# A change to a kernel

A Trainium2 kernel in raw Bass. Each change is traced through the code before it is run; then its result is given, and at the end why.

## The inputs

From the reference program:

~~~python
kernel_name = 'mk_decoder_postln_d4_seqx_r4_60b82e'
~~~

The reference program's inputs, by name, type and shape:

~~~text
x: float32 [8, 100, 256]
ctx_1024: float32 [8, 361, 256]
mask_SxS_bc0: bool [100, 100]
mask_Bx1xSxS2_ik0: int32 [8, 1, 100, 361]
L0_attn_Wq: float32 [256, 256]
L0_attn_Wk: float32 [256, 256]
L0_attn_Wv: float32 [256, 256]
L0_attn_Wo: float32 [256, 256]
L0_xattn_Wq: float32 [256, 256]
L0_xattn_bq: float32 [256]
L0_xattn_Wk: float32 [256, 256]
L0_xattn_bk: float32 [256]
L0_xattn_Wv: float32 [256, 256]
L0_xattn_bv: float32 [256]
L0_xattn_Wp: float32 [256, 256]
L0_xattn_bp: float32 [256]
L0_ffn_weight: float32 [256, 256]
L0_ffn_ln_gamma: float32 [256]
L0_ffn_ln_beta: float32 [256]
L1_attn_w_in: float32 [1024, 256]
L1_attn_w_conv: float32 [512, 1, 4]
L1_attn_w_xproj: float32 [96, 512]
L1_attn_w_dt: float32 [512, 64]
L1_attn_b_dt: float32 [512]
L1_attn_A_log: float32 [512, 16]
L1_attn_D: float32 [512]
L1_attn_w_out: float32 [256, 512]
L1_xattn_Wq: float32 [256, 1024]
L1_xattn_bq: float32 [1024]
L1_xattn_Wk: float32 [256, 1024]
L1_xattn_bk: float32 [1024]
L1_xattn_Wv: float32 [256, 1024]
L1_xattn_bv: float32 [1024]
L1_xattn_Wo: float32 [1024, 256]
L1_xattn_bo: float32 [256]
L1_ffn_wq: float32 [256, 256]
L1_ffn_wk: float32 [256, 256]
L1_ffn_wv: float32 [256, 256]
L1_ffn_wp: float32 [256, 256]
L1_ffn_wo: float32 [256, 256]
L1_ffn_ln1_g: float32 [256]
L1_ffn_ln1_b: float32 [256]
L1_ffn_ln2_g: float32 [256]
L1_ffn_ln2_b: float32 [256]
L1_ffn_sel_w: float32 [256, 32]
L1_ffn_keys: float32 [32, 256, 128]
L1_ffn_values: float32 [32, 128, 256]
L2_attn_norm_w: float32 [256]
L2_attn_Wq: float32 [256, 256]
L2_attn_Wk: float32 [256, 256]
L2_attn_Wv: float32 [256, 256]
L2_attn_Wbeta: float32 [8, 256]
L2_attn_bbeta: float32 [8]
L2_attn_Wig: float32 [8, 256]
L2_attn_big: float32 [8]
L2_attn_Wog: float32 [8, 256]
L2_attn_bog: float32 [8]
L2_attn_Wout: float32 [256, 256]
L2_attn_bout: float32 [256]
L2_xattn_Wq: float32 [256, 256]
L2_xattn_Wk: float32 [256, 256]
L2_xattn_Wv: float32 [256, 256]
L2_xattn_hist_W: float32 [256, 512]
L2_xattn_hist_b: float32 [512]
L2_xattn_hist_ln_g: float32 [512]
L2_xattn_hist_ln_b: float32 [512]
L2_xattn_ctx_W1: float32 [512, 128]
L2_xattn_ctx_b1: float32 [128]
L2_xattn_ctx_W2: float32 [128, 1]
L2_xattn_ctx_b2: float32 [1]
L2_xattn_kg_W1: float32 [512, 256]
L2_xattn_kg_b1: float32 [256]
L2_xattn_kg_ln_g: float32 [256]
L2_xattn_kg_ln_b: float32 [256]
L2_xattn_kg_W2: float32 [256, 144]
L2_xattn_kg_b2: float32 [144]
L2_xattn_proj_W: float32 [256, 256]
L2_xattn_proj_b: float32 [256]
L2_ffn_gate_w: float32 [15, 256]
L2_ffn_fc1_w: float32 [15, 512, 256]
L2_ffn_fc1_b: float32 [15, 512]
L2_ffn_geglu_mult: float32 [15, 256]
L2_ffn_fc2_w: float32 [15, 256, 256]
L2_ffn_fc2_b: float32 [15, 256]
L2_ffn_s_fc1_w: float32 [1024, 256]
L2_ffn_s_fc1_b: float32 [1024]
L2_ffn_s_geglu_mult: float32 [512]
L2_ffn_s_fc2_w: float32 [256, 512]
L2_ffn_s_fc2_b: float32 [256]
L3_attn_wqk: float32 [256, 256]
L3_attn_wov: float32 [256, 256]
L3_xattn_W_q: float32 [256, 256]
L3_xattn_W_k: float32 [256, 256]
L3_xattn_W_v: float32 [256, 256]
L3_xattn_W_o: float32 [256, 256]
L3_ffn_g_shared: float32 [256]
L3_ffn_W1_s: float32 [2, 256, 1024]
L3_ffn_b1_s: float32 [2, 1024]
L3_ffn_W2_s: float32 [2, 1024, 256]
L3_ffn_b2_s: float32 [2, 256]
L3_ffn_g_routed: float32 [256]
L3_ffn_W1_r: float32 [8, 256, 1024]
L3_ffn_b1_r: float32 [8, 1024]
L3_ffn_W2_r: float32 [8, 1024, 256]
L3_ffn_b2_r: float32 [8, 256]
L3_ffn_centroids: float32 [256, 8]
~~~

## The kernel

This version passes the check below. Parts that the changes do not touch are left out, as marked.

~~~python
from collections import namedtuple
from contextlib import ExitStack, contextmanager
import numpy as np
import concourse.bass as bass
import concourse.mybir as mybir
F32 = mybir.dt.float32
F32R = mybir.dt.float32r
I32 = mybir.dt.int32
U8 = mybir.dt.uint8
ALU = mybir.AluOpType
ACT = mybir.ActivationFunctionType
AX = mybir.AxisListType
B, S, D = 8, 100, 256
KEYS = 361
P = 128
KT = D // P
TOK = B * S
KROWS = 121
# ... lines 19 to 71 left out
def norm_sum_vector(dve, st, s, y, x_b, bias, j=0):
    steps = 1 if bias is None else 2
    dve.wait_ge(s.y_ready, j + 1)
    dve.tensor_tensor(st.resid[:, j, :], y, x_b, ALU.add).then_inc(s.resid_ready, 1)
    if bias is not None:
        dve.wait_ge(s.resid_ready, j * steps + 1)
        dve.tensor_tensor(st.resid[:, j, :], st.resid[:, j, :], bias, ALU.add).then_inc(s.resid_ready, 1)
    dve.wait_ge(s.resid_ready, (j + 1) * steps)
    norm_stats_vector(dve, st, s, j)
def norm_stats_vector(dve, st, s, j=0):
# ... lines 82 to 84 left out
def normalise_vector(dve, st, s, j=0, gain=None, shift=None):
# ... lines 86 to 96 left out
def rstd_pool(pool, st, s, j=0, eps=1e-5):
# ... lines 98 to 101 left out
def store_pool(pool, st, s, x_b, j=0):
    pool.wait_ge(s.xnew_ready, j + 1)
    pool.tensor_copy(x_b, st.xnew[:, j, :]).then_inc(s.x_stored, 1)
def turn_tensor(pe, st, s, bank, j=0):
    pe.wait_ge(s.xnew_ready, j + 1)
    for k in range(KT):
        last = pe.transpose(st.ps[:, bank, k * S:(k + 1) * S], st.xnew[:, j, k * P:(k + 1) * P], st.ident[0:S, 0:S])
    last.then_inc(s.xnew_turned, 1)
def store_scalar(act, st, s, bank, xt_b, j=0):
    act.wait_ge(s.xnew_turned, j + 1)
    act.activation(xt_b, st.ps[:, bank, 0:KT * S].rearrange("p (k t) -> p k t", k=KT), ACT.Copy)
def all_batches(nc, ctx, st, name):
    def sb(n, shape):
        return ctx.enter_context(nc.sbuf_tensor(f"{name}_{n}", shape, F32))
    wide = State()
    wide.ps, wide.ident, wide.minus_half, wide.xnew = st.ps, st.ident, st.minus_half, st.X
# ... lines 118 to 128 left out
def attention(nc, st, name, heads, hd, cross, w, bias=None, plus_one=False, mask=None, mask_dram=None,
# ... lines 130 to 138 left out
    groups = heads // pg
    steps = groups * per_turn
# ... lines 141 to 171 left out
        for i, (kind, part) in enumerate(parts):
            table[-1 if j == 0 else (j - 1) * groups + i * (groups - 1) // len(parts)].append((kind, j, part))
    through = [x for n in sorted(table) for x in table[n] if x[0] not in ("o", "norm")]
    place = {x: c for c, x in enumerate(through)}
    side_bank = lambda x: 6 + place[x] % 2
    with ExitStack() as ctx:
        def sb(n, shape, dt=F32):
            return ctx.enter_context(nc.sbuf_tensor(f"{name}_{n}", shape, dt))
# ... lines 180 to 216 left out
        with turns_of(nc, B // per_turn) as turn, stage_sems(nc, sems + NORM_SEMS, looped=B > per_turn) as s, nc.Block(no_gpsimd_drain=True) as block:
# ... lines 218 to 245 left out
            def _(sp):
                for j in range(per_turn):
# ... lines 248 to 252 left out
                    if bd is not None:
                        if j >= 2:
                            sp.wait_ge(s.masked_ready, (j - 1) * groups)
# ... lines 256 to 258 left out
            def _(pool):
                def tokens(j):
                    if not whole:
                        pool.tensor_copy(xcur[:, j], xT[:, :, batch(j), :]).then_inc(s.xcur_ready, 1)
                    if cross and not whole:
                        pool.tensor_copy(ctx_cur[:, j], st.ctxT[:, batch(j), :, :]).then_inc(s.ctx_ready, 1)
# ... lines 265 to 324 left out
            def _(pe):
                def issue(x):
# ... lines 327 to 344 left out
                    elif kind == "v":
                        t, col = part
                        rows = min(krows, nk - t * krows)
# ... lines 348 to 422 left out
                for n in sorted(table):
# ... lines 424 to 429 left out
                    if conv and 0 <= n < steps - 1:
                        scores(n + 1)
                    if conv and 0 <= n - 2 < steps:
# ... lines 433 to 437 left out
            def _(act):
                def copy_out(x):
# ... lines 440 to 455 left out
                    elif kind == "v":
                        t, col = part
                        rows = min(krows, nk - t * krows)
                        step = act.activation(vals[0:rows, j % nv, t, col:col + vw], st.ps[0:rows, bank, 0:vw], ACT.Copy)
# ... lines 460 to 465 left out
                def first_taps(n):
                    j, g = divmod(n, groups)
# ... lines 468 to 476 left out
                def exponentials(n):
                    j, g = divmod(n, groups)
# ... lines 479 to 485 left out
                for n in sorted(table):
                    if conv and 0 <= n < steps:
                        first_taps(n)
                    if conv and 0 <= n - turn_lag < steps:
                        copy_probs(act, n - turn_lag)
                    if 0 <= n - lag < steps:
# ... lines 492 to 496 left out
            def _(dve):
                def copy_out(x):
# ... lines 499 to 508 left out
                    elif kind == "v":
                        t, col = part
                        rows = min(krows, nk - t * krows)
                        dve.tensor_tensor(vals[0:rows, j % nv, t, col:col + vw], st.ps[0:rows, bank, 0:vw], bias["v"][0:rows, col:col + vw],
# ... lines 513 to 520 left out
                def convolve(n):
                    j, g = divmod(n, groups)
# ... lines 523 to 541 left out
                def maxima(n):
                    j, g = divmod(n, groups)
# ... lines 544 to 547 left out
                    rows = score_tile(n)
                    if masked:
# ... lines 550 to 562 left out
                        dve.tensor_tensor(s_sb[:, n % 2], rows, m, ALU.add).then_inc(s.masked_ready, 1)
                        dve.wait_ge(s.masked_ready, n + 1)
                        rows = s_sb[:, n % 2]
                    dve.tensor_reduce(nmax[:, j, g * pg:(g + 1) * pg], rows, AX.X, ALU.max, negate=True).then_inc(s.max_ready, 1)
                def outputs(j):
# ... lines 568 to 574 left out
                    dve.wait_ge(s.values_done, (j + 1) * groups)
# ... lines 576 to 581 left out
                for n in sorted(table):
                    if conv and 0 <= n < steps:
                        mask_scores(n)
                    if not conv and 0 <= n < steps:
                        maxima(n)
                    if not conv and 0 <= n - turn_lag < steps:
                        copy_probs(dve, n - turn_lag)
                    if conv and 0 <= n - 1 < steps:
                        convolve(n - 1)
                    if conv and 0 <= n - lag < steps:
# ... lines 592 to 602 left out
def quad_attention(nc, st, name, w, bias=None, plus_one=False, rope=None, mask_dram=None):
    H, HD = 16, 16
    quads = B * QUADS
    T = 3
    rows = [min(KROWS, KEYS - t * KROWS) for t in range(T)]
    S_BANK, T_BANK, O_BANK, SIDE = 0, 4, 6, 7
    HALF = B // 2
    with ExitStack() as ctx:
        def sb(n, shape, dt=F32):
            return ctx.enter_context(nc.sbuf_tensor(f"{name}_{n}", shape, dt))
# ... lines 613 to 633 left out
        with stage_sems(nc, sems + NORM_SEMS) as s, nc.Block(no_gpsimd_drain=True) as block:
# ... lines 635 to 732 left out
            def _(pe):
                def project(x):
# ... lines 735 to 744 left out
                    elif kind == "k":
                        for k in range(KT):
                            last = pe.matmul(st.ps[:, bank, 0:KEYS], w.k[:, k, part * P:(part + 1) * P], st.ctxT[:, j, k, :],
                                             start=(k == 0), stop=(k == KT - 1))
                        last.then_inc(s.k_ready, 1)
                    else:
                        for k in range(KT):
                            last = pe.matmul(st.ps[0:rows[part], bank, 0:D], st.ctxT[:, j, k, part * KROWS:part * KROWS + rows[part]], w.v[:, k, :],
# ... lines 753 to 774 left out
                def scores(h):
                    n, a = divmod(h, 2)
                    j, u = divmod(n, QUADS)
                    m, par = divmod(u, 2)
# ... lines 779 to 796 left out
                def turn(h):
                    n, a = divmod(h, 2)
# ... lines 799 to 808 left out
                def values(n):
                    j, u = divmod(n, QUADS)
                    m, par = divmod(u, 2)
# ... lines 812 to 848 left out
            def _(act):
# ... lines 850 to 870 left out
                def exponentials(h):
                    n, a = divmod(h, 2)
# ... lines 873 to 886 left out
                def copy_turned(h):
                    n, a = divmod(h, 2)
# ... lines 889 to 905 left out
            def _(dve):
                def copy_out(x):
# ... lines 908 to 936 left out
                    elif kind == "v":
# ... lines 938 to 940 left out
                        n = rows[part]
# ... lines 942 to 955 left out
                def maxima(h):
                    n, a = divmod(h, 2)
# ... lines 958 to 976 left out
                def copy_turned(h):
                    n, a = divmod(h, 2)
# ... lines 979 to 1004 left out
                for h in range(last):
                    j, i = divmod(h, 2 * QUADS)
# ... lines 1007 to 1020 left out
def self_heads(nc, st, name, w, bias=None, mask=None, conv=None, xT=None, inner=None, between=None):
# ... lines 1022 to 1024 left out
    HALF = B // 2
    AHEAD, STAGED = 3, 3
    LOADED = B - 1
    xT = st.XT if xT is None else xT
    with ExitStack() as ctx:
        def sb(n, shape, dt=F32):
            return ctx.enter_context(nc.sbuf_tensor(f"{name}_{n}", shape, dt))
# ... lines 1032 to 1044 left out
        staged = sb("staged", [S, STAGED, H // 2, REL]) if between else None
# ... lines 1046 to 1053 left out
        with stage_sems(nc, sems + NORM_SEMS) as s, nc.Block(no_gpsimd_drain=True) as block:
# ... lines 1055 to 1092 left out
            staged_tile = lambda part, i: staged[:, part // 2 % STAGED, 4 * (part % 2) + 2 * i:4 * (part % 2) + 2 * i + 2, :].rearrange("q h r -> q (h r)")
            def wait_staged(eng, part):
                unit = part // 2
                if unit >= STAGED:
                    eng.wait_ge(bd_stored[unit % STAGED], 16 * (unit // STAGED))
            def load(sp, j):
                for unit in (2 * j, 2 * j + 1):
                    sp.wait_ge(bd_stored[unit % STAGED], 16 * (unit // STAGED + 1))
# ... lines 1101 to 1103 left out
            if between:
                @block.sync
                def _(sp):
                    for j in range(B):
                        if j >= AHEAD:
                            load(sp, j - 1)
                        for unit in (2 * j, 2 * j + 1):
                            sp.wait_ge(s.bd_first_copied, 2 * unit + 2)
                            sp.wait_ge(s.bd_second_copied, 2 * unit + 2)
                            sp.dma_start(between.rows(j)[:, (unit % 2) * (H // 2):(unit % 2 + 1) * (H // 2), :], staged[:, unit % STAGED]).then_inc(bd_stored[unit % STAGED], 16)
# ... lines 1114 to 1144 left out
            def _(pe):
# ... lines 1146 to 1175 left out
                def positions(part):
                    j, q = divmod(part, 4)
# ... lines 1178 to 1195 left out
                def scores(j):
# ... lines 1197 to 1207 left out
                    for n in range(G):
                        m, par = divmod(n, 2)
# ... lines 1210 to 1214 left out
                def convolve(g):
                    j, r = divmod(g, G)
# ... lines 1217 to 1235 left out
                def values(j):
# ... lines 1237 to 1241 left out
                    for n in range(G):
                        m, par = divmod(n, 2)
# ... lines 1244 to 1305 left out
            def _(act):
# ... lines 1307 to 1326 left out
                def exponentials(g):
                    j, r = divmod(g, G)
# ... lines 1329 to 1336 left out
                def copy_turned(g):
                    j, r = divmod(g, G)
# ... lines 1339 to 1383 left out
            def _(dve):
# ... lines 1385 to 1401 left out
                def keep(g):
                    j, r = divmod(g, G)
# ... lines 1404 to 1409 left out
                def maxima(g):
                    j, r = divmod(g, G)
# ... lines 1412 to 1427 left out
                def copy_turned(g):
                    j, r = divmod(g, G)
# ... lines 1430 to 1500 left out
def wide_heads(nc, st, name, w, bias):
    H, HD, PAIRS, T = 16, 64, 8, 3
    rows = [min(KROWS, KEYS - t * KROWS) for t in range(T)]
# ... lines 1504 to 1524 left out
    with ExitStack() as ctx:
        def sb(n, shape, dt=F32):
            return ctx.enter_context(nc.sbuf_tensor(f"{name}_{n}", shape, dt))
# ... lines 1528 to 1544 left out
        with stage_sems(nc, sems + NORM_SEMS) as s, nc.Block(no_gpsimd_drain=True) as block:
# ... lines 1546 to 1579 left out
            def _(pe):
                def on_the_side(x):
# ... lines 1582 to 1591 left out
                    elif kind == "v":
                        j, u = divmod(n, 2)
                        wide = rows[part] + 1
# ... lines 1595 to 1615 left out
                def scores(p):
                    j, m = divmod(p, PAIRS)
# ... lines 1618 to 1635 left out
                def values(p):
                    half, i = divmod(p, PER_HALF)
# ... lines 1638 to 1643 left out
                    for t in range(T):
                        for r in range(2):
                            last = pe.matmul(o_tile[HD * r:HD * (r + 1), i * S:(i + 1) * S], vals[0:rows[t], half % 2, t, i * P + r * HD:i * P + (r + 1) * HD],
                                             probsT[0:rows[t], p % 2, r, t * S:(t + 1) * S], start=(t == 0), stop=(t == T - 1), tile_position=(0, HD * r))
# ... lines 1648 to 1667 left out
            def _(act):
# ... lines 1669 to 1674 left out
                def exponentials(p):
                    j, m = divmod(p, PAIRS)
# ... lines 1677 to 1697 left out
                def cut_context(j):
                    if j >= 2:
                        act.wait_ge(s.v_ready, T * 2 * (j - 1))
                    act.activation(r(x_high[:, j % 2, :, 0:KEYS]), st.ctxT[:, j], ACT.Copy).then_inc(s.x_high_set, 1)
# ... lines 1702 to 1723 left out
            def _(dve):
                def copy_out(x):
# ... lines 1726 to 1735 left out
                    elif kind == "v":
# ... lines 1737 to 1739 left out
                        dve.tensor_copy(vals[0:rows[part], n % 2, part, :], st.ps[0:rows[part], bank, 0:VW]).then_inc(s.v_copied, 1)
# ... lines 1741 to 1764 left out
                def rest_of_context(j):
# ... lines 1766 to 1768 left out
                    dve.tensor_tensor(r(x_low[:, j % 2, :, 0:KEYS]), st.ctxT[:, j], x_high[:, j % 2, :, 0:KEYS], ALU.subtract).then_inc(s.x_low_set, 1)
# ... lines 1770 to 1793 left out
def l0_ffn(nc, st, dram):
# ... lines 1795 to 1797 left out
    with ExitStack() as ctx:
        def sb(n, shape, dt=F32):
            return ctx.enter_context(nc.sbuf_tensor(f"l0f_{n}", shape, dt))
# ... lines 1801 to 1898 left out
def l1_attn(nc, st, dram):
    DIN, NS, R, TAPS = 512, 16, 64, 4
    M = DIN // P
    HALF = TOK // 2
# ... lines 1903 to 1909 left out
    with ExitStack() as ctx:
        def sb(n, shape, dt=F32):
            return ctx.enter_context(nc.sbuf_tensor(f"l1a_{n}", shape, dt))
        hs = sb("hs", [P, M, TOK])
        gate = sb("gate", [P, M, TOK])
        xdbl = sb("xdbl", [R + 2 * NS, TOK])
        delta = sb("delta", [P, M, TOK])
        with ExitStack() as ctx2:
            def sb2(n, shape, dt=F32):
                return ctx2.enter_context(nc.sbuf_tensor(f"l1a_{n}", shape, dt))
            hpad = sb2("hpad", [P, M, B, pad + S])
            vraw, ev, lg = (sb2(n, [P, M, TOK]) for n in ("vraw", "ev", "lg"))
            er = sb2("er", [P, M, TOK])
            with stage_sems(nc, ["hpad_zero", "proj_ready", "hs_raw", "gate_done", "conv_step", "hs_done", "xdbl_ready",
# ... lines 1924 to 1932 left out
                def _(pe):
# ... lines 1934 to 1944 left out
                    for j in range(2):
                        for k in range(M):
                            last = pe.matmul(st.ps[0:R + 2 * NS, j, 0:HALF], w_xp[:, k, :], hs[:, k, j * HALF:(j + 1) * HALF],
# ... lines 1948 to 1950 left out
                    for m in range(M):
# ... lines 1952 to 1955 left out
                        for j in range(2):
                            last = pe.matmul(st.ps[:, 4 + 2 * (m % 2) + j, 0:HALF], st.w["m_dt"][0:R + 2 * NS, m * P:(m + 1) * P],
# ... lines 1958 to 1960 left out
                def _(act):
# ... lines 1962 to 1976 left out
                    act.activation(xdbl[:].rearrange("p (j t) -> p j t", j=2), st.ps[0:R + 2 * NS, 0:2, 0:HALF], ACT.Copy).then_inc(s.xdbl_done, 1)
# ... lines 1978 to 1990 left out
                @block.vector
                def _(dve):
                    for m in range(M):
                        dve.wait_ge(s.hs_raw, m + 1)
                        acc = hs[:, m, :].rearrange("p (b t) -> p b t", t=S)
                        dve.tensor_scalar(acc, hpad[:, m, :, 0:S], w_conv[:, m, 0:1], None, ALU.mult).then_inc(s.conv_step, 1)
                        for j in range(1, TAPS):
                            dve.wait_ge(s.conv_step, TAPS * m + j)
                            dve.scalar_tensor_tensor(acc, hpad[:, m, :, j:j + S], w_conv[:, m, j:j + 1], acc,
                                                     ALU.mult, ALU.add).then_inc(s.conv_step, 1)
                    for m in range(M):
                        rest = er[:, m, :]
                        dve.wait_ge(s.exp_done, m + 1)
                        dve.tensor_scalar(rest, ev[:, m, :], 1.0, 1.0, ALU.add, ALU.subtract).then_inc(s.sp_step, 1)
                        dve.wait_ge(s.sp_step, 3 * m + 1)
                        dve.tensor_tensor(rest, ev[:, m, :], rest, ALU.subtract).then_inc(s.sp_step, 1)
                        dve.wait_ge(s.sp_step, 3 * m + 2)
                        dve.wait_ge(s.v_done, m + 1)
                        dve.scalar_tensor_tensor(rest, vraw[:, m, :], 0.0, rest, ALU.max, ALU.add).then_inc(s.sp_step, 1)
                    for m in range(M):
                        dve.wait_ge(s.sp_step, 3 * m + 3)
                        dve.wait_ge(s.log_done, m + 1)
                        dve.tensor_tensor(delta[:, m, :], lg[:, m, :], er[:, m, :], ALU.add).then_inc(s.delta_done, 1)
        halves = lambda t: t[:].rearrange("p m (j t) -> p m j t", j=2)
        hs_h, gate_h, delta_h = halves(hs), halves(gate), halves(delta)
        rows_dram = nc.dram_tensor("l1a_rows_spilled", (2, NS, 2, HALF), F32).ap()
# ... lines 2017 to 2051 stand in the diff
                def _(sp):
                    for c in range(2):
                        sp.dma_start(rows_dram[:, :, c, :].rearrange("j i t -> i j t"),
                                     xdbl[R + c * NS:R + (c + 1) * NS, :].rearrange("i (j t) -> i j t", j=2)).then_inc(s.rows_stored, 16)
                    def store_key(u):
                        sp.wait_ge(s.key_copied, u + 1)
                        sp.dma_start(st.keys64[u], key_sb[:, u % STAGED, :]).then_inc(key_stored[u % STAGED], 16)
# ... lines 2059 to 2071 stand in the diff
                @block.gpsimd
                def _(pool):
                    def times_c(n):
                        g = n // M
                        pool.wait_ge(s.scan_done, n + 1)
                        if n >= DONE:
                            pool.wait_ge(s.sum_done, n - DONE + 1)
                        pool.tensor_tensor(zc[:, n % DONE, :], z(n), rows[:, g % RING, 1, :], ALU.mult).then_inc(s.zc_pool, 1)
# ... lines 2080 to 2092 stand in the diff
                        if on_pool(n):
                            times_c(n)
                @block.scalar
                def _(act):
                    def copy_key(u):
                        if u == 0:
                            act.wait_ge(st.pack_loaded[4], 16)
                        if u >= STAGED:
                            act.wait_ge(key_stored[u % STAGED], 16 * (u // STAGED))
                        act.wait_ge(s.key_ready, u + 1)
                        act.activation(key_sb[:, u % STAGED, :], key_bank(u), ACT.Identity, bias=st.w["a4bk"][:, u % 8:u % 8 + 1]).then_inc(s.key_copied, 1)
                    for n in range(steps):
                        j, i, m, g = step(n)
                        if n >= 2:
                            act.wait_ge(s.scan_done, n - 1)
# ... lines 2108 to 2116 stand in the diff
                    def times_c(n):
                        j, i, m, g = step(n)
                        wait_rows(dve, g)
                        dve.wait_ge(s.scan_done, n + 1)
                        if n >= DONE:
                            dve.wait_ge(s.sum_done, n - DONE + 1)
# ... lines 2123 to 2129 stand in the diff
                        dve.tensor_tensor(tile, hs_h[:, m, j, :], tile, ALU.mult).then_inc(s.tile_done, 1)
                    for n in range(steps):
                        dve.wait_ge(s.da_reset, n + 1)
                        dve.wait_ge(s.dbx_ready, n + 1)
                        if on_pool(n):
                            if n >= 6:
                                dve.wait_ge(s.zc_pool, pool_before(n) - 1)
                        elif dve_before(n) >= 2:
                            dve.wait_ge(s.zc_dve, dve_before(n) - 1)
# ... lines 2139 to 2167 stand in the diff
            def _(pool):
                for j in range(B):
                    rstd_pool(pool, wide, s, j)
            @block.tensor
            def _(pe):
                for j in range(B):
                    for k in range(M):
                        last = pe.matmul(st.ps[0:S, j, 0:D], gate[:, k, j * S:(j + 1) * S], w_out[:, k, :], start=(k == 0), stop=(k == M - 1))
                    last.then_inc(s.y_ready, 1)
                for j in range(B):
                    turn_tensor(pe, wide, s, j, j)
            @block.scalar
            def _(act):
                for j in range(B):
                    store_scalar(act, wide, s, j, st.XT[:, :, j, :], j)
            @block.vector
            def _(dve):
                all_norms_vector(dve, wide, s, lambda j: norm_sum_vector(dve, wide, s, st.ps[0:S, j, 0:D], st.X[:, j, :], None, j))
GATE_SEMS = ["logits_ready", "score_ready", "score_step", "top_ready", "picked_ready", "left_ready", "gate_step",
             "gate_ready", "gate_turned", "gateT_stored", "first_loaded"]
class Gate:
    def __init__(self, nc, ctx, name, experts, top, ones_in_front, ones_behind, turns_per_gate=1):
        def sb(n, shape):
            return ctx.enter_context(nc.sbuf_tensor(f"{name}_{n}", shape, F32))
        self.experts, self.top, self.front = experts, top, ones_in_front
        self.marks = 8 - top
        self.width = ones_in_front + experts + ones_behind
# ... lines 2195 to 2242 left out
def experts(nc, st, name, kind, units, weights_in, gate, gate_row, inputs, b2, routed=None):
    HALF = TOK // 2
# ... lines 2245 to 2252 left out
    with ExitStack() as ctx:
        def sb(n, shape, dt=F32):
            return ctx.enter_context(nc.sbuf_tensor(f"{name}_{n}", shape, dt))
# ... lines 2256 to 2267 left out
        with stage_sems(nc, sems) as s, nc.Block(no_gpsimd_drain=True) as block:
# ... lines 2269 to 2301 left out
            def _(sp):
                def body(i, _):
                    for sl in sorted({sl for _, sl, _ in tiles_of(i)}):
# ... lines 2305 to 2313 left out
                        sp.dma_start(gates[sl][:], gate_rows[gate_row(i, sl)].partition_broadcast(P)).then_inc(gates_loaded[sl], 16)
# ... lines 2315 to 2456 left out
def experts_tail(nc, st, name, out=None):
# ... lines 2458 to 2492 left out
class Routes:
    SLOTS = 4
    def __init__(self, nc, ctx, st, name, experts, top, units, first_unit, unit_cols, constants, spare):
        def sb(n, shape, dt=F32):
            return ctx.enter_context(nc.sbuf_tensor(f"{name}_{n}", shape, dt))
# ... lines 2498 to 2501 left out
        self.steps = constants[0:S, 0:ROW_TILES]
        self.below = constants[0:S, ROW_TILES:ROW_TILES + E * E].rearrange("s (e f) -> s e f", e=E)
        self.numbers = constants[0:S, ROW_TILES + E * E:ROW_TILES + E * E + self.tiles]
        self.before, self.ones = sb("before", [S, S]), sb("ones", [S, S])
# ... lines 2506 to 2517 left out
        self.rows = nc.dram_tensor(f"{name}_rows", (self.tiles * P, D), F32).ap()
# ... lines 2519 to 2528 left out
    def sync_clear(self, sp, s):
        sp.wait_ge(s.constants_set, 1)
        src = self.zeros.unsqueeze(1).to_broadcast([P, self.tiles, D])
        sp.dma_start(self.rows.rearrange("(i p) d -> p i d", p=P), src).then_inc(self.cleared, 16)
    def tensor_rank(self, pe, st, s):
# ... lines 2534 to 2539 left out
        for b in range(B - 1):
            rest = [S, B - 1 - b, self.experts]
            last = pe.matmul(C[:, b + 1:B, :], self.ones[:], self.sel[:, b, :].unsqueeze(1).to_broadcast(rest), start=False, stop=(b == B - 2))
# ... lines 2543 to 2546 left out
    def vector_route(self, dve, st, s, gate):
# ... lines 2548 to 2550 left out
        dve.tensor_tensor(self.over[:], total.unsqueeze(2).to_broadcast([S, E, ROW_TILES]),
                          self.steps.unsqueeze(1).to_broadcast([S, E, ROW_TILES]), ALU.is_gt).then_inc(s.route_step, 1)
# ... lines 2553 to 2586 left out
    def pool_scatter(self, pool):
        pool.wait_ge(self.cleared, 16)
        for b in range(B):
            for k in range(self.top):
                pool.indirect_dma_start(self.rows, bass.IndirectOffsetOnAxis(self.row[:, b, k:k + 1], 0),
# ... lines 2592 to 2601 left out
def routed_experts(nc, st, routes, gain):
    N, R = routes.tiles, routes.SLOTS
# ... lines 2604 to 2607 left out
    with ExitStack() as ctx:
        def sb(n, shape, dt=F32):
            return ctx.enter_context(nc.sbuf_tensor(f"{name}_routed_{n}", shape, dt))
# ... lines 2611 to 2616 left out
        sems = [f"rows_loaded{i}" for i in range(ROW_SLOTS)] + ["x_turned", "x_cut", "x_split", "w1_cut", "w1_split", "w2_cut", "w2_split",
                "h_ready", "gelu_done", "h_cut", "h_split", "second_done", "y_copied"]
        with stage_sems(nc, sems) as s, nc.Block(no_gpsimd_drain=True) as block:
            rows_loaded = [s.rows_loaded0, s.rows_loaded1, s.rows_loaded2, s.rows_loaded3, s.rows_loaded4, s.rows_loaded5]
# ... lines 2621 to 2624 left out
            y_bank = lambda i: st.ps[:, 2 + i % 2, 0:D]
# ... lines 2626 to 2631 left out
            def _(sp):
                def load_rows(i):
                    after(sp, s.x_turned, i - ROW_SLOTS + 1)
                    sp.dma_start(x_rows[:, i % ROW_SLOTS, :], routes.rows[i * P:(i + 1) * P, :]).then_inc(rows_loaded[i % ROW_SLOTS], 16)
# ... lines 2636 to 2653 left out
            def _(pe):
                def turn_rows(i):
                    pe.wait_ge(rows_loaded[i % ROW_SLOTS], 16 * (i // ROW_SLOTS + 1))
# ... lines 2657 to 2674 left out
                def second(u):
# ... lines 2676 to 2680 left out
                    for j in range(4):
                        hi, lo = r(h_high[u % 2][:, j, :]), r(h_low[u % 2][:, j, :])
                        pe.matmul(y_bank(i), hi, r(w2(w_low, u, j)), start=(h == 0 and j == 0), stop=False)
                        pe.matmul(y_bank(i), hi, r(w2(w_high, u, j)), start=False, stop=False)
                        last = pe.matmul(y_bank(i), lo, r(w2(w_high, u, j)), start=False, stop=(h == 1 and j == 3))
# ... lines 2686 to 2721 left out
            def _(dve):
# ... lines 2723 to 2735 left out
                def copy_results(i):
                    dve.wait_ge(s.second_done, 2 * (i + 1))
                    after(dve, routes.stored[i % 2], 16 * (i // 2))
                    dve.tensor_copy(y_rows[i % 2][:], y_bank(i)).then_inc(s.y_copied, 1)
# ... lines 2740 to 2758 left out
def routed_tail(nc, st, routes, out=None):
# ... lines 2760 to 2819 left out
        st.yT = sb("yT", [P, KT, TOK])
# ... lines 2821 to 2865 left out
def l3_ffn(nc, st, dram):
    E, TOP, EPS = 8, 2, float(np.finfo(np.float32).eps)
    with ExitStack() as ctx:
        sb = lambda n, shape: ctx.enter_context(nc.sbuf_tensor(f"l3f_{n}", shape, F32))
        st.yT = sb("yT", [P, KT, TOK])
# ... lines 2871 to 2873 left out
        routes = Routes(nc, ctx, st, "l3f", E, TOP, dram["l3_ffn_units"], 8, KT * 2 * P + 2 * D + 2, st.w["f11route"], st.ctxT[:].rearrange("p b k n -> p (b k n)"))
        xn = routes.xn
        with ExitStack() as ctx2:
            sb2 = lambda n, shape: ctx2.enter_context(nc.sbuf_tensor(f"l3f_{n}", shape, F32))
            ss, ms, rrms = sb2("ss", [S, B]), sb2("ms", [S, B]), sb2("rrms", [S, B])
# ... lines 2879 to 2939 left out
def l1_ffn(nc, st, dram):
# ... lines 2941 to 2945 left out
    with ExitStack() as ctx:
        sb = lambda n, shape: ctx.enter_context(nc.sbuf_tensor(f"l1f_{n}", shape, F32))
        x2T = sb("xT", [P, KT, B, S])
        with ExitStack() as ctx2:
            sb2 = lambda n, shape: ctx2.enter_context(nc.sbuf_tensor(f"l1f_{n}", shape, F32))
            pT = sb2("pT", [P, KT, REL])
# ... lines 2952 to 2987 left out
            self_heads(nc, st, "l1f", weights(st, "f5"), xT=x2T, inner=InnerNorm(st.w["f5g2"][0:S, :], st.w["f5s2"][0:S, :], x2T),
                       between=Between(pT=pT, rows=position_rows, skewed=skewed))
        st.yT = sb("yT", [P, KT, TOK])
# ... lines 2991 to 3016 left out
def l2_attn(nc, st, dram):
# ... lines 3018 to 3026 left out
    with ExitStack() as ctx:
        def sb(n, shape):
            return ctx.enter_context(nc.sbuf_tensor(f"l2a_{n}", shape, F32))
# ... lines 3030 to 3179 left out
def l2_xattn(nc, st, dram):
    H, C, TAPS, NT, EPS = 16, 512, 9, 3, 1e-5
# ... lines 3182 to 3189 left out
    with ExitStack() as ctx:
        sb = lambda n, shape, dt=F32: ctx.enter_context(nc.sbuf_tensor(f"l2x_{n}", shape, dt))
        keep, mask_add = sb("keep", [S, S]), sb("mask_add", [S, S])
        with ExitStack() as ctx2:
            sb2 = lambda n, shape: ctx2.enter_context(nc.sbuf_tensor(f"l2x_{n}", shape, F32))
            KEPT = 6
            eh, sq = sb2("eh", [P, KEPT, CT, KEYS]), sb2("sq", [P, 2, CT, KEYS])
            sq_sum, g1T, aw = sb2("sq_sum", [P, 2, KEYS]), sb2("g1T", [P, 2, KEYS]), sb2("aw", [P, 4, KEYS])
            hvar, hrstd, rstd_wide = sb2("hvar", [KROWS, 2, NT]), sb2("hrstd", [KROWS, 2, NT]), sb2("rstd_wide", [KROWS, 2, NT, P])
            awmax, awsum, awinv, ccT = sb2("awmax", [P, B]), sb2("awsum", [P, B]), sb2("awinv", [P, B]), sb2("ccT", [P, CT, B])
            w_mean, b_sum, b_centred = sb2("w_mean", [P, KT]), sb2("b_sum", [P, 1]), sb2("b_centred", [P, CT])
            w2_wide, ones = sb2("w2_wide", [P, P]), sb2("ones", [P, P])
            ZERO_ROWS = 100
            zeros = sb2("zeros", [ZERO_ROWS, B * LINE // ZERO_ROWS])
# ... lines 3204 to 3209 left out
            with stage_sems(nc, sems) as s, nc.Block(no_gpsimd_drain=True) as block:
# ... lines 3211 to 3241 left out
                def _(pe):
                    def project(n):
                        for c in range(CT):
                            if n >= 1:
                                pe.wait_ge(s.eh_copied, CT * (n - 1) + c + 1)
                            for k in range(KT):
                                last = pe.matmul(st.ps[:, c, 0:KEYS], w_hist[:, k, c * P:(c + 1) * P], st.ctxT[:, n, k, :], start=(k == 0), stop=(k == KT - 1))
# ... lines 3249 to 3390 left out
            kp, kpT, kern8 = sb2("kp", [B, D]), sb2("kpT", [P, KT, B]), sb2("kern8", [B, H, TAPS])
            kstats, kmv, kvar, krstd = sb2("kstats", [B, 6]), sb2("kmv", [B, 2]), sb2("kvar", [B, 1]), sb2("krstd", [B, 1])
            kmax, ksum = sb2("kmax", [B, H]), sb2("ksum", [B, H])
            net_rows = sb2("net_rows", [B, 3 * D + W2])
# ... lines 3395 to 3397 left out
            sems = ["k1_ready", "kp_step", "kvar_done", "krstd_done", "kp_normed", "kp_done", "kp_turned", "kpT_done", "k2_ready", "kern_step",
                    "kern_exp", "kern8_done", "taps_stored", "mask_loaded", "rows_loaded", "keep_done"]
            with stage_sems(nc, sems) as s, nc.Block(no_gpsimd_drain=True) as block:
                @block.sync
                def _(sp):
                    sp.dma_start(net_rows[:], dram["kernel_net_rows"]).then_inc(s.rows_loaded, 16)
# ... lines 3404 to 3435 left out
                def _(dve):
                    dve.wait_ge(s.rows_loaded, 16)
# ... lines 3438 to 3507 left out
def rows_on_partitions(*parts):
    rows = np.concatenate(parts)
    return np.concatenate([rows, np.zeros((P - len(rows), rows.shape[1]), rows.dtype)])
# ... lines 3511 to 3522 left out
    mult = np.concatenate([a["L2_ffn_geglu_mult"], np.stack([sm[:f], sm[f:]])])
# ... lines 3524 to 3537 left out
def pack_plan():
    T = lambda n: (lambda a: k_major(a[n].T))
# ... lines 3540 to 3601 left out
def program(nc, dram, out, stages):
    plan = pack_plan()
    st = State()
    with ExitStack() as ctx:
        def sb(n, shape, dt=F32):
            return ctx.enter_context(nc.sbuf_tensor(n, shape, dt))
        st.X = sb("X", [S, B, D])
        st.XT = sb("XT", [P, KT, B, S])
        st.ctxT = sb("ctxT", [P, B, KT, KEYS])
        st.ps = ctx.enter_context(nc.psum_tensor("ps", [P, 8, BANK], F32))
        st.resid, st.xnew = sb("resid", [S, TURN, D]), sb("xnew", [S, TURN, D])
        st.stats, st.meanvar = sb("stats", [S, TURN, 6]), sb("meanvar", [S, TURN, 2])
        st.vareps, st.rstd = sb("vareps", [S, TURN]), sb("rstd", [S, TURN])
        st.minus_half = sb("minus_half", [P, 1])
        st.tables = sb("tables_sb", [P, sum(n for _, n in TABLES)])
        ends = np.cumsum([n for _, n in TABLES])
        st.ident, st.causal, st.causal_high, heads16, heads64, st.quarter16, st.minus_quarter16 = (st.tables[:, int(end) - n:int(end)] for (_, n), end in zip(TABLES, ends))
        st.head_mask = {16: heads16, 64: heads64}
        st.w = {}
# ... lines 3621 to 3633 left out
        pack_loaded = {i: ctx.enter_context(nc.semaphore(f"pack{i}_loaded")) for i in packs}
        st.routing = [ctx.enter_context(nc.semaphore(f"routing{i}")) for i in range(4 + Routes.SLOTS)]
        st.x_out, st.out = ctx.enter_context(nc.semaphore("x_out")), out
        st.pack_loaded = pack_loaded
        st.keys64 = nc.dram_tensor("l1x_keys", (8 * B, P, KEYS), F32).ap()
        SETS.append(SemaphoreSets(nc))
        with nc.Block(no_gpsimd_drain=True) as block:
            @block.sync
            def _(sp):
                sp.dma_start(packs[stages[0]], dram[f"pack{stages[0]}"]).then_inc(pack_loaded[stages[0]], 16)
# ... lines 3644 to 3650 left out
        for n, i in enumerate(stages):
            if n == 0:
                nc.sync.dma_start(st.ctxT[:], dram["ctx_features"]).then_inc(ctx_loaded, 16)
            if n + 1 < len(stages):
                nxt = stages[n + 1]
                nc.sync.dma_start(packs[nxt], dram[f"pack{nxt}"]).then_inc(pack_loaded[nxt], 16)
            for eng in (nc.tensor, nc.vector, nc.scalar, nc.gpsimd):
                eng.wait_ge(pack_loaded[i], 16)
# ... lines 3659 to 3706 left out
~~~

## The check

Each version is built for the chip and then run in the instruction-level simulator with its race detector on. The run must end, and the outputs must be finite and agree with the reference within bounds. A version can fail by a data race, a semaphore race, a deadlock, NaN or inf, wrong values, a read of memory that it has not written, or a refusal by the build. The simulator fills memory that was never written with NaN and refuses most reads of bytes that still belong to an earlier tile. The race detector takes semaphore waits and drains, with what follows from them, as order. Queue order serves between TensorE's matmuls and transposes, except in the row-tile case below; on another engine it does not order a compute instruction's write after an earlier compute instruction's read, whatever the distance. It also counts as data races, when nothing orders them, two engines on one PSUM bank and 32-partition quadrant, reads included; two matmuls from different row tiles of one tiling mode into one bank and quadrant; and two Pool instructions in which different Q7 cores both read or both write the same 16 partitions, the cores being counted from each operand's start partition. A wait on an engine's compute instruction covers its earlier compute instructions. Most reads of SBUF or PSUM bytes last written under another tensor's name are refused, padding included.

## Change 1, to the kernel above

~~~diff
--- before.py
+++ after.py
@@ -2017,35 +2017,38 @@
         with ExitStack() as ctx2:
             def sb2(n, shape):
                 return ctx2.enter_context(nc.sbuf_tensor(f"l1a_{n}", shape, F32))
-            BUFS, RING = 4, 4
+            BUFS, RING = 4, 6
             rows = sb2("rows", [P, RING, 2, HALF])
             DONE = 8
             dbx, zc = sb2("dbx", [P, BUFS, HALF]), sb2("zc", [P, DONE, HALF])
-            z_dve, z_pool = sb2("z_dve", [P, 2, HALF]), sb2("z_pool", [P, 2, HALF])
-            KEY_TILES, STAGED, KEY_LAG = 8 * B, 3, 6
+            z_pool = sb2("z_pool", [P, 2, HALF])
+            KEY_TILES, KEYS_AHEAD, STAGED, KEY_LAG = 8 * B, 6, 3, 5
             key_sb = sb2("key_sb", [P, STAGED, KEYS])
             w_key = st.w["a4k"].rearrange("p (k n) -> p k n", k=KT)
-            key_bank = lambda u: st.ps[:, 6 + u % 2, 0:KEYS]
-            dx = sb2("dx", [P, 2, M, HALF])
-            per_half = M * NS
-            steps = 2 * per_half
-            groups = 2 * NS
-            y_bank = lambda m: st.ps[:, m, 0:HALF]
+            key_bank = lambda u: st.ps[:, 2 + u % 2, 0:KEYS]
+            dx = sb2("dx", [P, 4, HALF])
+            per_pair = 2 * NS
+            steps = 2 * M * NS
+            groups = steps // 2
+            FINISH_LAG = 3
+            y_bank = lambda m: st.ps[:, m % 2, 0:HALF]
+            key_halves = lambda n: 2 * KEYS_AHEAD + n * 2 * (KEY_TILES - KEYS_AHEAD) // steps
+            keys_copied = lambda n: KEYS_AHEAD if n <= KEY_LAG else key_halves(n - KEY_LAG) // 2
             da = lambda n: st.ps[:, 4 + n % 2, 0:HALF]
             on_pool = lambda n: n % 3 == 2
             pool_before = lambda n: n // 3
             dve_before = lambda n: n - pool_before(n)
-            z = lambda n: z_pool[:, pool_before(n) % 2, :] if on_pool(n) else z_dve[:, dve_before(n) % 2, :]
+            z = lambda n: z_pool[:, pool_before(n) % 2, :] if on_pool(n) else st.ps[:, 6 + dve_before(n) % 2, 0:HALF]
             row_sems = [f"rows_loaded{r}" for r in range(RING)]
             with stage_sems(nc, ["rows_stored", "dx_ready", "da_ready", "da_reset", "dbx_ready", "scan_done",
                                  "zc_dve", "zc_pool", "sum_done", "skip_done", "tile_done", "key_ready", "key_copied",
                                  "key_stored0", "key_stored1", "key_stored2"] + row_sems) as s, nc.Block(no_gpsimd_drain=True) as block:
-                rows_loaded = [s.rows_loaded0, s.rows_loaded1, s.rows_loaded2, s.rows_loaded3]
+                rows_loaded = [s.rows_loaded0, s.rows_loaded1, s.rows_loaded2, s.rows_loaded3, s.rows_loaded4, s.rows_loaded5]
                 key_stored = [s.key_stored0, s.key_stored1, s.key_stored2]
                 def step(n):
-                    j, rest = divmod(n, per_half)
-                    i, m = divmod(rest, M)
-                    return j, i, m, n // M
+                    pair, rest = divmod(n, per_pair)
+                    i, part = divmod(rest, 2)
+                    return pair // 2, i, pair % 2 * 2 + part, n // 2
                 def wait_rows(eng, g):
                     eng.wait_ge(rows_loaded[g % RING], 16 * (g // RING + 1))
                 @block.sync
@@ -2059,13 +2062,16 @@
                     sp.wait_ge(s.rows_stored, 32)
                     for g in range(groups):
                         if g >= RING:
-                            sp.wait_ge(s.zc_dve, dve_before((g - RING + 1) * M))
-                            sp.wait_ge(s.zc_pool, pool_before((g - RING + 1) * M))
-                        sp.dma_start(rows[:, g % RING], rows_dram[g // NS, g % NS].partition_broadcast(P)).then_inc(rows_loaded[g % RING], 16)
+                            sp.wait_ge(s.zc_dve, dve_before((g - RING + 1) * 2))
+                            sp.wait_ge(s.zc_pool, pool_before((g - RING + 1) * 2))
+                        sp.dma_start(rows[:, g % RING], rows_dram[g // (2 * NS), g % NS].partition_broadcast(P)).then_inc(rows_loaded[g % RING], 16)
+                        if g == RING - 1:
+                            for u in range(KEYS_AHEAD):
+                                store_key(u)
                         if g >= RING:
-                            store_key(2 * (g - RING))
-                            store_key(2 * (g - RING) + 1)
-                    for u in range(2 * (groups - RING), KEY_TILES):
+                            for u in range(keys_copied(2 * (g - RING)), keys_copied(2 * (g - RING + 1))):
+                                store_key(u)
+                    for u in range(keys_copied(2 * (groups - RING)), KEY_TILES):
                         store_key(u)
                     for r in range(STAGED):
                         sp.wait_ge(key_stored[r], 16 * len(range(r, KEY_TILES, STAGED)))
@@ -2080,13 +2086,13 @@
                     for n in range(steps):
                         j, i, m, g = step(n)
                         if i == 0:
-                            pool.tensor_tensor(dx[:, j, m, :], delta_h[:, m, j, :], hs_h[:, m, j, :], ALU.mult).then_inc(s.dx_ready, 1)
+                            pool.tensor_tensor(dx[:, m, :], delta_h[:, m, j, :], hs_h[:, m, j, :], ALU.mult).then_inc(s.dx_ready, 1)
                             pool.wait_ge(s.dx_ready, j * M + m + 1)
-                        if m == 0:
+                        if m % 2 == 0:
                             wait_rows(pool, g)
                         if n >= BUFS:
                             pool.wait_ge(s.scan_done, n - BUFS + 1)
-                        pool.tensor_tensor(dbx[:, n % BUFS, :], dx[:, j, m, :], rows[:, g % RING, 0, :], ALU.mult).then_inc(s.dbx_ready, 1)
+                        pool.tensor_tensor(dbx[:, n % BUFS, :], dx[:, m, :], rows[:, g % RING, 0, :], ALU.mult).then_inc(s.dbx_ready, 1)
                         if n >= 3 and on_pool(n - 3):
                             times_c(n - 3)
                     for n in range(steps - 3, steps):
@@ -2108,9 +2114,12 @@
                         act.activation(da(n), delta_h[:, m, j, :], ACT.Exp, scale=a_log[:, m, i:i + 1]).then_inc(s.da_ready, 1)
                         act.wait_ge(s.da_ready, n + 1)
                         act.mul(st.ps[:, 4 + n % 2, 0:HALF:S], st.ps[:, 4 + n % 2, 0:HALF:S], 0.0).then_inc(s.da_reset, 1)
-                        if n >= KEY_LAG and n % 2 == 0:
-                            copy_key((n - KEY_LAG) // 2)
-                    for u in range((steps - KEY_LAG) // 2, KEY_TILES):
+                        if n == 1:
+                            for u in range(KEYS_AHEAD):
+                                copy_key(u)
+                        for u in range(keys_copied(n), keys_copied(n + 1)):
+                            copy_key(u)
+                    for u in range(keys_copied(steps), KEY_TILES):
                         copy_key(u)
                 @block.vector
                 def _(dve):
@@ -2123,7 +2132,7 @@
                         dve.tensor_tensor(zc[:, n % DONE, :], z(n), rows[:, g % RING, 1, :], ALU.mult).then_inc(s.zc_dve, 1)
                     def finish(j, m):
                         tile = gate_h[:, m, j, :]
-                        dve.wait_ge(s.sum_done, (j + 1) * per_half - M + m + 1)
+                        dve.wait_ge(s.sum_done, (2 * j + m // 2 + 1) * per_pair - 1 + m % 2)
                         dve.scalar_tensor_tensor(hs_h[:, m, j, :], hs_h[:, m, j, :], st.w["m_d"][:, m:m + 1], y_bank(m),
                                                  ALU.mult, ALU.add).then_inc(s.skip_done, 1)
                         dve.wait_ge(s.skip_done, j * M + m + 1)
@@ -2139,29 +2148,34 @@
                         dve.tensor_tensor_scan(z(n), da(n), dbx[:, n % BUFS, :], 0.0, ALU.mult, ALU.add).then_inc(s.scan_done, 1)
                         if n >= 1 and not on_pool(n - 1):
                             times_c(n - 1)
-                        if per_half + 2 <= n < per_half + 2 + M:
-                            finish(0, n - per_half - 2)
+                        pair, part = divmod(n - FINISH_LAG, per_pair)
+                        if pair >= 1 and part < 2:
+                            finish((pair - 1) // 2, (pair - 1) % 2 * 2 + part)
                     if not on_pool(steps - 1):
                         times_c(steps - 1)
-                    for m in range(M):
+                    for m in (2, 3):
                         finish(1, m)
                 @block.tensor
                 def _(pe):
+                    def key_half(v):
+                        u, k = divmod(v, 2)
+                        b, pair = divmod(u, 8)
+                        if k == 0 and u >= 2:
+                            pe.wait_ge(s.key_copied, u - 1)
+                        last = pe.matmul(key_bank(u), w_key[:, k, pair * P:(pair + 1) * P], st.ctxT[:, b, k, :], start=(k == 0), stop=(k == KT - 1))
+                        if k == KT - 1:
+                            last.then_inc(s.key_ready, 1)
+                    pe.wait_ge(st.pack_loaded[4], 16)
+                    for v in range(2 * KEYS_AHEAD):
+                        key_half(v)
                     for n in range(steps):
                         j, i, m, g = step(n)
                         pe.wait_ge(*((s.zc_pool, pool_before(n) + 1) if on_pool(n) else (s.zc_dve, dve_before(n) + 1)))
-                        if j == 1 and i == 0:
-                            pe.wait_ge(s.skip_done, m + 1)
+                        if i == 0 and n >= per_pair:
+                            pe.wait_ge(s.skip_done, j * M + m - 1)
                         pe.matmul(y_bank(m), st.ident, zc[:, n % DONE, :], start=(i == 0), stop=(i == NS - 1)).then_inc(s.sum_done, 1)
-                        u, k = divmod(n, 2)
-                        b, pair = divmod(u, 8)
-                        if n == 0:
-                            pe.wait_ge(st.pack_loaded[4], 16)
-                        if k == 0 and u >= 2:
-                            pe.wait_ge(s.key_copied, u - 1)
-                        part = pe.matmul(key_bank(u), w_key[:, k, pair * P:(pair + 1) * P], st.ctxT[:, b, k, :], start=(k == 0), stop=(k == KT - 1))
-                        if k == KT - 1:
-                            part.then_inc(s.key_ready, 1)
+                        for v in range(key_halves(n), key_halves(n + 1)):
+                            key_half(v)
         wide = all_batches(nc, ctx, st, "l1a")
         with stage_sems(nc, NORM_SEMS) as s, nc.Block(no_gpsimd_drain=True) as block:
             @block.gpsimd
~~~

### Trace

1. Hunks in order:
- Setup: RING 4→6. `z_dve` moves from SBUF to PSUM banks 6/7, keys move to banks 2/3, y goes from four banks to banks 0/1. `dx` becomes [P,4,HALF]. `step` now runs in pairs of m. `key_halves` and `keys_copied` are new, and there are two more `rows_loaded` semaphores.
- Sync: the row-reuse waits use 2 steps per group, the DRAM index becomes `g // (2 * NS)`, and key stores are rescheduled.
- Pool: `dx[:, m]`, with row waits at even m.
- Scalar: six key copies at n == 1, then copies by `keys_copied`.
- Vector: the `sum_done` target in `finish`, and when `finish` is called.
- Tensor: `key_half`, twelve halves in front, new `skip_done` waits.

2. Constants: HALF=400, M=4, NS=16, so per_pair=32, steps=128, groups=64, KEY_TILES=64. `rows` grows by 2·2·400·4 = 6400 B per partition, `z_dve` frees 3200 B and `dx` frees 6400 B. SBUF use falls by 3200 B. PSUM: y 0/1, keys 2/3, da 4/5, z 6/7, all disjoint. Each row is at most 1600 B in a 2 KiB bank. The body of `stage_sems` is left out, so its capacity for 22 names cannot be counted; the verdict does not lean on it.

3. `step`: n=0 → (0,0,0,0); n=1 → (0,0,1,0); n=31 → (0,15,1,15); n=32 → (0,0,2,16); n=64 → (1,0,0,32); n=127 → (1,15,3,63). All 128 (j,i,m) occur once. Row g must be state i=g%16 of half g//32, and `rows_dram[g // (2 * NS), g % NS]` gives that.

4. Are any rows overwritten early? Load g reuses the slot of g-6 and waits for zc counts over the first 2(g-5) steps, i.e. groups through g-6. At g=6 that is `dve_before(2)`=2, `pool_before(2)`=0: steps 0 and 1. A finished zc follows its scan, which waited on `dbx_ready`, so the channel-0 read is covered too. Pool waits for rows at m%2==0, the first step of each group. Vector waits in every `times_c`, and every group has at least one Vector step. Those waits also precede the next increment of the same slot's semaphore, so there is no semaphore race.

5. Is z in PSUM legal? The scan reads one PSUM tensor (`da`) and SBUF `dbx`, and writes fp32 to PSUM. `times_c` on Vector reads PSUM z and SBUF rows. The Trainium skill's PSUM page says a second PSUM tensor input reads as zeros; no Vector instruction here has two. Pool steps take `z_pool`, so GpSimd never touches PSUM. Reuse of a z bank: the scan of Vector index d waits `zc_dve` ≥ d-1, so index d-2 has been read. For Pool, n=8 waits `zc_pool` ≥ 1. Both hold.

6. `dx` is overwritten at n=64 (m=0) after its last read at n=30, both on Pool. Queue order does not serve here. At n=63 Pool waited `scan_done` ≥ 60, and scan 59 waited `dbx_ready` ≥ 60, which covers the read at 30. For m=1 (last read 31), 2 and 3 (reads 62, 63; rewritten at 96, 97) the same chain holds. `dx_ready` targets j*4+m+1 match issue order 0,1,32,33,64,….

7. y banks. Pair 1 begins at n=32, bank 0, waiting `skip_done` ≥ 0+2-1 = 1, which is finish(0,0). n=33 waits 2. n=64 waits 3, finish(0,2); n=65 waits 4; n=96 waits 5; n=97 waits 6. Each is the last reader of the bank. `finish` waits: (0,0): 31, after step 30; (0,1): 32; (1,3): 4·32-1+1=128. Each bank holds one accumulation group at a time, so `first_mm` clearing its own bank harms nothing. Calls: n=35,36 → (0,0),(0,1); 67,68 → (0,2),(0,3); 99,100 → (1,0),(1,1); tail (1,2),(1,3). At n=0, divmod(-3,32)=(-1,29), no call. `skip_done` self-waits 1..8 follow this order.

8. `finish` rewrites `hs_h[:, m, j]`. Pool read it for dx(j,m) at the pair's start, long before through dbx and scan. Other pairs read other m or j. It closes.

9. Key counts: `key_halves(0)`=12, `key_halves(128)`=12+116=128, so all 64 tiles. `keys_copied(0..6)`=6, `keys_copied(128)`=key_halves(123)//2=61, and the scalar tail copies 61..63. Sync stores 0..5 at g=5. From g=6 the ranges chain from `keys_copied(0)` to `keys_copied(116)`, then the tail. No tile is missed or repeated. Bank u%2 is rewritten after `key_copied` ≥ u-1, i.e. copy u-2. Copy u waits for the store of u-3.

10. Start-up deadlock? Tensor needs key_copied 1 for u=2. Scalar reaches n=1 with no scan wait and copies 0,1,2; copy 3 needs store 0. Sync gets to g=5 with no zc wait, then stores 0..5. All six drain.

11. Steady state: copies at Scalar step n use halves below key_halves(n-4), issued by Tensor through step n-5. Six steps are worth 2.72 tiles, so the store of u-3 is issued when Sync has waited for at most n-4 zc counts, through step n-5. That zc on Vector follows scan n-4; on Pool it follows dbx n-2, needing `scan_done` n-5. Both are available with Scalar already past step n's da, and they need sums only through about n-13. Row loads for those steps depend on stores from around ten steps earlier. No cycle.

12. Can the key waits stop Tensor before the sum a finish needs? Step 30 has passed key_halves(30)=39 halves, u up to 19, needing key_copied 18. That comes by Scalar step 31, which needs `scan_done` 30; Vector at n=35 has issued scan 35. Step 32 on Tensor waits for finish(0,0) at Vector n=35, and Scalar steps through 36 need Tensor only through step 31. finish(0,1) at n=36 needs sum 32, before the block at n=33. Scalar step 37 copies no key; Scalar step 38 needs Tensor step 33, released by then. The pattern repeats at 64 and 96. The circle stays open.

13. Moved matmuls: key halves now run before the first zc wait and read `w_key` and `st.ctxT`. `pe.wait_ge(st.pack_loaded[4], 16)` stands before them. The ctxT load is issued at the first stage, and its waiting line is left out; the old n=0 matmul had no wait on `ctx_loaded` in this block either. The earlier block's use of banks 2/3 lies behind its Block end.

14. Cross-engine bank use: Scalar copies bank u%2 of keys while Tensor fills the other; Vector scans da(n) while Scalar fills da(n+1), and the reuse waits `scan_done` n-1. Banks 6/7 are Vector only. zc slots wait `sum_done` n-7.

15. Weighing: no fault found in order, counts, operands or space. The riskiest new access is the reuse of y bank 0 at n=32, closed by `pe.wait_ge(s.skip_done, j * M + m - 1)`, with the finish lag keeping that wait out of the key and scan circle. The unseen semaphore capacity is a small residual risk. The forecast is a pass.

Verdict before the run: it passes the check (chance of passing: 90 in 100).

### Result

The version failed with a data race.

~~~text
RaceCondition: Single-core race (core 0)
WRITE(l1a_rows) without proper synchronization with prior op READ(l1a_rows) which is Pool instruction #98, but this WRITE is only synchronized with Pool instructions through #94. The current op is SDMA packets on HWDGE queue of SP (qSPDynamicHW) engines 0,1,2,3,4,5,6,7,8,9,10,11,12,13,14,15 (#23 on engine 0).
Prior Instruction I-4984 :  PL TensorTensor wait:S[scan_done]>=3 out=[dt.float32@l1a_zc_set+800:[[3200, 128], [1, 400]]] in=[dt.float32@l1a_z_pool_set:[[800, 128], [1, 400]], dt.float32@l1a_rows_set+400:[[4800, 128], [1, 400]]] op=AluOpType.mult  update:S[zc_pool]++1
Current Instruction I-4675 :  SP DMACopy wait:S[zc_pool]>=0 out=[dt.float32@l1a_rows_set:[[4800, 128], [1, 800]]] in=[dt.float32@l1a_rows_spilled_set+4800:[[0, 128], [1, 800]]] queue=qSPDynamicHW mode=Copy oob_is_err=True cce_op=AluOpType.bypass single_packet=False ant_dge_precooked=True  update:S[rows_loaded0]+=16
~~~

## Trying a fix

The prior instruction is Pool's `times_c(2)`: it waits `scan_done` >= 3, writes `zc` at +800 (slot 2) and reads `rows` at +400, which is channel 1 of slot 0. The current one is Sync's load g=6 into slot 0, from source offset 4800 = 6 * 800, waiting `zc_pool` >= 0 because `pool_before(2)` is 0. Under the new `step`, step 2 belongs to group 1, at +1200. Pool's helper still computes `g = n // M`, with M = 4, so it reads group 0. The change made a group two steps long in `step` and in the Sync waits, and left this line behind. It would also multiply by a wrong state's row. The repair must make Pool's group match `step`; longer Sync waits would keep the wrong operand. The Vector helper already takes `g` from `step(n)`; no other printed place in this block keeps the old division.

~~~diff
--- before.py
+++ after.py
@@ -2079,5 +2079,5 @@
                 def _(pool):
                     def times_c(n):
-                        g = n // M
+                        g = n // 2
                         pool.wait_ge(s.scan_done, n + 1)
                         if n >= DONE:
~~~

Pool step 2 now reads slot 1, whose reload at g=7 waits `zc_pool` >= `pool_before(4)` = 1, so that read is counted. In general load g waits for all steps through group g-6. Pool has already waited for the row, since `times_c(n - 3)` follows `dbx` step n. No space or count changes. A fault hidden in the key, scan and store schedule or in left-out lines remains possible, but the recounts of those close. Chance of passing: 91 in 100.

The patched version passed the check.

The pass confirms the cause and the forecast: with `g = n // 2` the race is gone, the outputs agree with the reference, and no second fault shows in the check, though the patched version was not run on a chip. The patch cures the fault. It adds no wait and takes back no part of the change. No other printed place needs mending.

## Why change 1 failed

A slot's reload must wait for every read made through that slot, and its waits count steps by the group that `step` assigns, so each reader has to derive its slot from that same group. Before the change four steps shared a group, and load g=4 waited for `pool_before(4)` = 1, which is exactly Pool's read at n=2.

A chip would be harmed. Even with lucky timing, n=2 multiplies state 1 by state 0's row. The DMA can also replace the row during the read, since only a completion wait orders them.

The trace in hindsight. Step 4 went wrong in its conclusion that no row is overwritten early. Its count, "i.e. groups through g-6", is right under `step`. But it took that count to cover every read of the slot, and never put a number into the index line of Pool's own `times_c`. That line stood in the kernel, outside the diff hunks, while the hunks around it changed the group to two steps.

Step 3 checked that `rows_dram` delivers row g correctly but not that each consumer selects the same g. Step 5 looked at `times_c` for operand legality only, not for its row index. Step 15's "no fault found in order, counts, operands" is therefore false twice: a race and a wrong operand row. The space sum in step 2 and the PSUM bank map recount correctly.

To carry over. When a change redefines how steps map to a ring slot, evaluate every consumer's own index expression, unchanged lines included, at the first step where old and new formulas differ, and compare it with the step counts that the slot's reload waits for.
